# A change to a kernel

A Trainium2 kernel in Tile for eight cores. Each change is traced through the code before it is run; then its result is given, and at the end why.

## The inputs

From the reference program:

~~~python
kernel_name = 'mk_recurrent_d2_jaxref_r8_68408b'
~~~

The reference program's inputs, by name, type and shape, before any split over the cores:

~~~text
L0_attn_x: bfloat16 [1, 2048, 128]
L0_attn_kernel: bfloat16 [3, 16, 128, 64]
L0_attn_WO: bfloat16 [1, 1024, 128]
L0_ffn_W1: bfloat16 [512, 128]
L0_ffn_b1: bfloat16 [512]
L0_ffn_W2: bfloat16 [128, 512]
L0_ffn_b2: bfloat16 [128]
L1_attn_qkv_w: bfloat16 [3072, 128]
L1_attn_out_w: bfloat16 [128, 1024]
L1_attn_bias_p: bfloat16 [16, 1, 1]
L1_attn_bias_a: bfloat16 [16, 1, 1]
L1_attn_rope_freqs: bfloat16 [32]
L1_ffn_Wr: bfloat16 [128, 8]
L1_ffn_br: bfloat16 [8]
L1_ffn_ln_g: bfloat16 [128]
L1_ffn_ln_b: bfloat16 [128]
L1_ffn_W1: bfloat16 [8, 128, 512]
L1_ffn_b1: bfloat16 [8, 512]
L1_ffn_W2: bfloat16 [8, 512, 128]
L1_ffn_b2: bfloat16 [8, 128]
~~~

## The kernel

This version passes the check below. Lines that stand in the diff are not repeated here, as marked.

~~~python
import math
import concourse.bass as bass
from concourse import mybir
F32 = mybir.dt.float32
BF = mybir.dt.bfloat16
HF = mybir.dt.float16
I32 = mybir.dt.int32
AF = mybir.ActivationFunctionType
OP = mybir.AluOpType
AX = mybir.AxisListType
EPS = 1e-5
TWO_PI = 2.0 * math.pi
C1 = 6.28125
C2 = TWO_PI - C1
MAGIC = 12582912.0
PI_LO = 3.1415925
NCH = 4
GROUPS = [list(range(8))]
def input_shard_spec():
    cores = ("core_a", "core_b", "hbm")
    return {
        "L0_attn_kernel": (None, cores, None, None),
        "L1_attn_bias_p": (cores, None, None),
        "L1_attn_bias_a": (cores, None, None),
    }
def kernel(tc, ins, outs):
# ... lines 27 to 33 stand in the diff
    es = ExitStack()
    with es:
        sb = es.enter_context(tc.sbuf_pool(name="sb", bufs=1))
        wk = es.enter_context(tc.sbuf_pool(name="wk", bufs=2))
# ... lines 38 to 50 stand in the diff
                out=xt[c][:], in_=x_in[0, c * 512 : (c + 1) * 512, :].rearrange("(p a) d -> p a d", a=4)
            )
            if c == 0:
                w0 = T([128, 3, 2, 64], BF, "w0")
                nc.sync.dma_start(out=w0[:], in_=ins["L0_attn_kernel"][:].rearrange("c h m d -> m c h d"))
                prow = T([1, 4], BF, "prow")
                nc.scalar.dma_start(out=prow[:, 0:2], in_=ins["L1_attn_bias_p"][:].rearrange("h a b -> (a b) h"))
                nc.scalar.dma_start(out=prow[:, 2:4], in_=ins["L1_attn_bias_a"][:].rearrange("h a b -> (a b) h"))
                frow = T([1, 32], BF, "frow")
                nc.scalar.dma_start(out=frow[:], in_=ins["L1_attn_rope_freqs"][:].rearrange("(o f) -> o f", o=1))
        w1n = T([128, 4, 128], BF, "w1n")
        nc.sync.dma_start(out=w1n[:], in_=ins["L0_ffn_W1"][:].rearrange("(ft p) e -> p ft e", p=128))
        w2n = T([128, 512], BF, "w2n")
        nc.sync.dma_start(out=w2n[:], in_=ins["L0_ffn_W2"][:, :])
        fb1 = T([1, 512], BF, "fb1")
# ... lines 66 to 71 stand in the diff
                out=xo[64 * (c % 2) : 64 * (c % 2) + 64, c // 2, :], in_=x_in[0, bass.ds(pid * 64 + c * 512, 64), :]
            )
        qw = T([128, 3, 128], BF, "qw")
        for s in range(3):
            nc.sync.dma_start(out=qw[:, s, :], in_=ins["L1_attn_qkv_w"][bass.ds(pid * 128 + s * 1024, 128), :])
        wo0 = T([128, 8, 128], BF, "wo0")
        wo_v = ins["L0_attn_WO"][0].rearrange("(d r hl) m -> hl d r m", r=8, hl=2)
        for hl in range(2):
            nc.sync.dma_start(out=wo0[hl * 64 : (hl + 1) * 64, :, :], in_=wo_v[hl])
        ow = T([128, 1024], BF, "ow")
        nc.sync.dma_start(out=ow[:], in_=ins["L1_attn_out_w"][:, :])
        wr = T([128, 8], BF, "wr")
        nc.sync.dma_start(out=wr[:], in_=ins["L1_ffn_Wr"][:, :])
        br = T([1, 8], BF, "br")
        nc.sync.dma_start(out=br[:], in_=ins["L1_ffn_br"][:].rearrange("(o f) -> o f", o=1))
        gb = T([1, 256], BF, "gb")
        nc.sync.dma_start(out=gb[:, 0:128], in_=ins["L1_ffn_ln_g"][:].rearrange("(o f) -> o f", o=1))
        nc.sync.dma_start(out=gb[:, 128:256], in_=ins["L1_ffn_ln_b"][:].rearrange("(o f) -> o f", o=1))
        mw1 = T([128, 8, 512], BF, "mw1")
        nc.sync.dma_start(out=mw1[:], in_=ins["L1_ffn_W1"][:].rearrange("e d f -> d e f"))
        mb1 = T([8, 512], BF, "mb1")
        nc.sync.dma_start(out=mb1[:], in_=ins["L1_ffn_b1"][:, :])
        mw2 = T([128, 4, 8, 128], BF, "mw2")
        for ft in range(4):
            nc.sync.dma_start(
                out=mw2[:, ft], in_=ins["L1_ffn_W2"][:, ft * 128 : (ft + 1) * 128, :].rearrange("e p d -> p e d")
            )
# ... lines 99 to 120 stand in the diff
        G.iota(posa_i[:, 0:32], pattern=[[64, 32]], base=0, channel_multiplier=0)
# ... lines 122 to 167 stand in the diff
        V0 = T([128, 16, 2, 65], HF, "V0")
# ... lines 169 to 183 stand in the diff
                V.bn_stats(out=st[:], in_=xt[c][:, a, :])
# ... lines 185 to 213 stand in the diff
            tmp = wk.tile([128, 2], F32, name="tern_tmp")
            V.tensor_copy(out=abh[:, 0:1], in_=ab[:])
            V.tensor_sub(out=tmp[:, 0:1], in0=ab[:], in1=abh[:, 0:1])
# ... lines 217 to 222 stand in the diff
            th = wk.tile([128, 2], F32, name="tern_th")
# ... lines 224 to 264 stand in the diff
                    f = 2 * k + j
# ... lines 266 to 272 stand in the diff
                    PE.matmul(py[:, 0:128], lhsT=hT[:, f, b * 128 : (b + 1) * 128], rhs=w2T[:, f, :], start=(f == 0), stop=False)
# ... lines 274 to 280 stand in the diff
        wrf = T([128, 8], F32, "wrf")
        brf = T([1, 8], F32, "brf")
        gcol = T([128, 2], F32, "gcol")
        iota8 = T([128, 8], F32, "iota8")
        sel = T([8, 8, 128], BF, "sel")
        Cc = T([128, 2048], F32, "Cc")
        Ss = T([128, 2048], F32, "Ss")
        def l1_weights():
            pt = misc(BF)
            for s in range(3):
                PE.transpose(pt[:, s * 128 : (s + 1) * 128], qw[:, s, :], identb[:])
            V.tensor_copy(out=qwT[:], in_=pt[:, 0:384].rearrange("m (s f) -> m s f", s=3))
            v4 = pt[:, 0:256].rearrange("m (s h two d) -> m (s h) two d", s=2, h=2, two=2)
# ... lines 294 to 311 stand in the diff
            for q in range(4):
                V.tensor_scalar(out=ssin[q * 32 : (q + 1) * 32], in0=sc_t[q * 32 : (q + 1) * 32, 0], scalar1=(-1.0, 1.0)[q % 2],
                                scalar2=None, op0=OP.mult)
        def rope_tables(c):
            ca = sc_t[:, 1, 8 * c : 8 * c + 8].unsqueeze(2).to_broadcast([128, 8, 64])
            sa = sc_t[:, 0, 8 * c : 8 * c + 8].unsqueeze(2).to_broadcast([128, 8, 64])
            ssa = ssin[:, 8 * c : 8 * c + 8].unsqueeze(2).to_broadcast([128, 8, 64])
            cb = sc_t[:, 1, 32:96].unsqueeze(1).to_broadcast([128, 8, 64])
            sb_ = sc_t[:, 0, 32:96].unsqueeze(1).to_broadcast([128, 8, 64])
            ssb = ssin[:, 32:96].unsqueeze(1).to_broadcast([128, 8, 64])
            cs = slice(c * 512, (c + 1) * 512)
            t1 = wk.tile([128, 8, 64], F32, name="rt1")
            cv = Cc[:, cs].rearrange("p (a b) -> p a b", a=8)
            sv = Ss[:, cs].rearrange("p (a b) -> p a b", a=8)
            G.tensor_tensor(out=cv, in0=ca, in1=cb, op=OP.mult)
            G.tensor_tensor(out=t1[:], in0=sa, in1=sb_, op=OP.mult)
            G.tensor_tensor(out=cv, in0=cv, in1=t1[:], op=OP.subtract)
            t2 = wk.tile([128, 8, 64], F32, name="rt2")
            G.tensor_tensor(out=sv, in0=ssa, in1=cb, op=OP.mult)
            G.tensor_tensor(out=t2[:], in0=ca, in1=ssb, op=OP.mult)
# ... lines 332 to 351 stand in the diff
            for h in range(2):
                for qt in range(4):
                    PE.matmul(accs[h][:, qt, :], lhsT=e[:, h, qt * 128 : (qt + 1) * 128], rhs=Vm[:, t, h, :],
                              start=(t == 0 and qt == 0), stop=(t == 15 and qt == 3))
        def finish(L, qc):
# ... lines 357 to 372 stand in the diff
        shared = [t[:] for t in orecv[0] + orecv[1] + xg + fin]
        cc = es.enter_context(tc.collective(replica_groups=GROUPS, shared_outs=shared, sems=16))
        sem_i = [0]
        def a2a(dst, src):
            s = cc.sems[sem_i[0]]
            sem_i[0] += 1
            inc = cc.remote_dma_broadcast_einops(dst[:], src[:], remote_sem=s, rearrange="R p S f -> S p R f")
            cc.wait_inc(s, inc, acquire=[dst[:]])
        def ag(dst, src):
            s = cc.sems[sem_i[0]]
            sem_i[0] += 1
            inc = cc.remote_dma_broadcast_einops(dst[:], src, remote_sem=s, repeat="R p f -> S p R f")
            cc.wait_inc(s, inc, acquire=[dst[:]])
        x1 = T([128, 2, 128], F32, "x1")
        xn1 = T([128, 2, 128], F32, "xn1")
        mv1 = T([128, 2, 2], F32, "mv1")
        rs1 = T([128, 2], F32, "rs1")
        xn1T = T([128, 2, 128], F32, "xn1T")
        g1 = T([128, 2, 128], F32, "g1")
# ... lines 392 to 398 stand in the diff
        def combine0(c):
            b, rows = c // 2, slice(64 * (c % 2), 64 * (c % 2) + 64)
            pp = out_proj(0, c)
            t = wk.tile([128, 128], F32, name="cmb")
            V.tensor_mul(out=t[rows], in0=pp, in1=g0[rows, b, :])
            V.tensor_add(out=x1[rows, b, :], in0=t[rows], in1=xo[rows, b, :])
            st = wk.tile([128, 6], F32, name="st1")
            V.bn_stats(out=st[rows], in_=x1[rows, b, :])
            V.bn_aggr(out=mv1[rows, b, :], in_=st[rows])
# ... lines 408 to 448 stand in the diff
            PE.matmul(pl[:, 0:8], lhsT=onesf[:], rhs=brf[:], start=False, stop=True)
            lg = wk.tile([128, 8], F32, name="lg")
            V.tensor_copy(out=lg[:], in_=pl[:, 0:8])
# ... lines 452 to 470 stand in the diff
            V.tensor_copy(out=ohT[:], in_=po[0:8, 0:128])
            v2 = wk.tile([128, 2], F32, name="v2")
            V.tensor_mul(out=v2[:, 0:1], in0=rs1[:, b : b + 1], in1=rs1[:, b : b + 1])
# ... lines 474 to 485 stand in the diff
                for j in range(4):
# ... lines 487 to 500 stand in the diff
                for f in range(4):
                    PE.matmul(py[:], lhsT=hr[:, f, :], rhs=mw2[:, f, 4 * k : 4 * k + 4, :], start=(f == 0), stop=(f == 3))
                for j in range(4):
                    e = 4 * k + j
                    if e == 0:
                        V.tensor_scalar(out=ya[:], in0=py[:, 0:128], scalar1=oh[:, 0:1], scalar2=None, op0=OP.mult)
# ... lines 507 to 516 stand in the diff
            pp = out_proj(1, c)
            t = wk.tile([128, 128], F32, name="cmb")
            V.tensor_mul(out=t[rows], in0=pp, in1=g1[rows, b, :])
            xf = wk.tile([64, 128], BF, name="xf")
# ... lines 521 to 562 stand in the diff
~~~

## The check

Each version is built for the chip and then run in the instruction-level simulator with its race detector on. The run must end, and the outputs must be finite and agree with the reference within bounds. A version can fail by a data race, a semaphore race, a deadlock, NaN or inf, wrong values, a read of memory that it has not written, or a refusal by the build. The simulator fills memory that was never written with NaN and refuses most reads of bytes that still belong to an earlier tile. Tile gives a tile its slot at its first write; tiles of one tag take their slots in the order in which the code first writes them, while other ready work may be reordered; a deadlock over slots is found when the kernel is built.

## Change 1, to the kernel above

~~~diff
--- before.py
+++ after.py
@@ -27,7 +27,6 @@
     nc = tc.nc
     out = outs[0]
     x_in = ins["L0_attn_x"]
-    pid = nc.sync.partition_id()
     V, A, G, PE = nc.vector, nc.scalar, nc.gpsimd, nc.tensor
     fdram = nc.dram_tensor("bias_rows", [2, 4096], BF)
     from contextlib import ExitStack
@@ -38,13 +37,14 @@
         ep = es.enter_context(tc.sbuf_pool(name="ep", bufs=4))
         ps_s = es.enter_context(tc.tile_pool(name="ps_s", bufs=2, space=bass.MemoryType.PSUM))
         ps_a = es.enter_context(tc.tile_pool(name="ps_a", bufs=1, space=bass.MemoryType.PSUM))
-        ps_m = es.enter_context(tc.tile_pool(name="ps_m", bufs=2, space=bass.MemoryType.PSUM))
+        ps_m = es.enter_context(tc.tile_pool(name="ps_m", bufs=1, space=bass.MemoryType.PSUM))
+        es.enter_context(tc.manual_schedule())
         def T(shape, dt, name):
             return sb.tile(shape, dt, name=name)
-        def misc(dt=F32):
+        def misc(dt=F32, track="b"):
             if dt != F32:
-                return ps_m.tile([128, 1024], dt, name="misc_b", tag="misc")
-            return ps_m.tile([128, 512], F32, name="misc", tag="misc")
+                return ps_m.tile([128, 1024], dt, name="misc_h" + track, tag="misc" + track)
+            return ps_m.tile([128, 512], F32, name="misc" + track, tag="misc" + track)
         xt = [T([128, 4, 128], BF, f"xt{c}") for c in range(NCH)]
         for c in range(NCH):
             nc.sync.dma_start(
@@ -66,6 +66,7 @@
         nc.sync.dma_start(out=fb1[:], in_=ins["L0_ffn_b1"][:].rearrange("(o f) -> o f", o=1))
         fb2 = T([1, 128], BF, "fb2")
         nc.sync.dma_start(out=fb2[:], in_=ins["L0_ffn_b2"][:].rearrange("(o f) -> o f", o=1))
+        pid = nc.sync.partition_id()
         xo = T([128, 2, 128], BF, "xo")
         for c in range(NCH):
             nc.sync.dma_start(
@@ -99,22 +100,21 @@
         mb2 = T([8, 128], BF, "mb2")
         nc.sync.dma_start(out=mb2[:], in_=ins["L1_ffn_b2"][:, :])
         identb = T([128, 128], BF, "identb")
+        identh = T([128, 128], HF, "identh")
+        identf = T([128, 128], F32, "identf")
+        half = T([128, 16], F32, "half")
+        onesb = T([1, 256], BF, "onesb")
+        onesh = T([1, 256], HF, "onesh")
+        onesf = T([1, 128], F32, "onesf")
+        allone = T([128, 128], BF, "allone")
         V.memset(identb[:], 0.0)
+        V.memset(onesb[:], 1.0)
+        V.memset(half[:], -0.5)
+        V.memset(onesh[:], 1.0)
+        V.memset(onesf[:], 1.0)
+        V.memset(allone[:], 1.0)
         G.affine_select(out=identb[:], in_=identb[:], pattern=[[-1, 128]], base=0, channel_multiplier=1,
                         compare_op=OP.not_equal, fill=1.0)
-        identh = T([128, 128], HF, "identh")
-        V.tensor_copy(out=identh[:], in_=identb[:])
-        half = T([128, 16], F32, "half")
-        V.memset(half[:], -0.5)
-        onesb = T([1, 256], BF, "onesb")
-        V.memset(onesb[:], 1.0)
-        onesh = T([1, 256], HF, "onesh")
-        V.memset(onesh[:], 1.0)
-        onesf = T([1, 128], F32, "onesf")
-        V.memset(onesf[:], 1.0)
-        identf = T([128, 128], F32, "identf")
-        allone = T([128, 128], BF, "allone")
-        V.memset(allone[:], 1.0)
         dist_i = T([128, 32], I32, "dist_i")
         G.iota(dist_i[:], pattern=[[1, 32]], base=-2047, channel_multiplier=32)
         posa_i = T([128, 96], I32, "posa_i")
@@ -122,46 +122,46 @@
         G.iota(posa_i[:, 32:96], pattern=[[1, 64]], base=0, channel_multiplier=0)
         iota8_i = T([128, 8], I32, "iota8_i")
         G.iota(iota8_i[:], pattern=[[1, 8]], base=0, channel_multiplier=0)
-        pm = misc()
-        PE.matmul(pm[:, 0:4], lhsT=onesb[:, 0:128], rhs=prow[:], start=True, stop=True)
-        frow4 = T([1, 4, 32], BF, "frow4")
-        V.tensor_copy(out=frow4[:], in_=frow[:].unsqueeze(1).to_broadcast([1, 4, 32]))
-        PE.matmul(pm[:, 4:5], lhsT=frow4[:].rearrange("o a f -> o (a f)"), rhs=onesb[:, 0:1], start=True, stop=True)
-        pab = T([128, 8], F32, "pab")
-        V.tensor_copy(out=pab[:, 0:5], in_=pm[:, 0:5])
-        V.tensor_scalar(out=pab[:, 0:2], in0=pab[:, 0:2], scalar1=0.01, scalar2=-1.0, op0=OP.max, op1=OP.mult)
-        V.tensor_scalar(out=pab[:, 2:4], in0=pab[:, 2:4], scalar1=0.01, scalar2=None, op0=OP.max)
+        V.tensor_copy(out=identh[:], in_=identb[:])
         dist = T([128, 32], F32, "dist")
         dist_f = T([128, 32], F32, "dist_f")
         V.tensor_copy(out=dist_f[:], in_=dist_i[:])
         V.scalar_tensor_tensor(out=dist[:], in0=dist_f[:], scalar=-1.0, in1=dist_f[:], op0=OP.mult, op1=OP.max)
+        frow4 = T([1, 4, 32], BF, "frow4")
+        V.tensor_copy(out=frow4[:], in_=frow[:].unsqueeze(1).to_broadcast([1, 4, 32]))
+        pm = misc()
+        PE.matmul(pm[:, 0:4], lhsT=onesb[:, 0:128], rhs=prow[:], start=True, stop=True)
+        PE.matmul(pm[:, 4:5], lhsT=frow4[:].rearrange("o a f -> o (a f)"), rhs=onesb[:, 0:1], start=True, stop=True)
+        pab = T([128, 8], F32, "pab")
+        V.tensor_copy(out=pab[:, 4:5], in_=pm[:, 4:5])
+        V.tensor_scalar(out=pab[:, 0:4], in0=pm[:, 0:4], scalar1=0.01, scalar2=None, op0=OP.max)
         kb = T([128, 2, 32], F32, "kb")
         frw = T([128, 2, 32], BF, "frw")
         for h in range(2):
             A.activation(kb[:, h, :], dist[:], AF.Ln, scale=pab[:, 2 + h : 3 + h], bias=1.0)
+        V.tensor_scalar(out=pab[:, 0:2], in0=pab[:, 0:2], scalar1=-1.0, scalar2=None, op0=OP.mult)
         ang = T([128, 96], F32, "ang")
-        V.tensor_copy(out=ang[:], in_=posa_i[:])
-        V.tensor_scalar(out=ang[:], in0=ang[:], scalar1=pab[:, 4:5], scalar2=None, op0=OP.mult)
         rk = T([128, 2, 96], F32, "rk")
         rr = T([128, 2, 96], F32, "rr")
         sc_t = T([128, 2, 96], F32, "sc_t")
-        for k in range(2):
-            V.tensor_scalar(out=rk[:, k], in0=ang[:], scalar1=1.0 / TWO_PI, scalar2=0.25 * k, op0=OP.mult, op1=OP.add)
-        V.tensor_scalar(out=rk[:], in0=rk[:], scalar1=MAGIC, scalar2=None, op0=OP.add)
-        V.tensor_scalar(out=rk[:], in0=rk[:], scalar1=MAGIC, scalar2=None, op0=OP.subtract)
-        angb = ang[:].unsqueeze(1).to_broadcast([128, 2, 96])
-        V.scalar_tensor_tensor(out=rr[:], in0=rk[:], scalar=-C1, in1=angb, op0=OP.mult, op1=OP.add)
-        V.scalar_tensor_tensor(out=rr[:], in0=rk[:], scalar=-C2, in1=rr[:], op0=OP.mult, op1=OP.add)
-        V.tensor_scalar(out=rr[:, 1], in0=rr[:, 1], scalar1=math.pi / 2, scalar2=None, op0=OP.add)
-        V.tensor_scalar(out=rr[:], in0=rr[:], scalar1=PI_LO, scalar2=-PI_LO, op0=OP.min, op1=OP.max)
-        A.activation(sc_t[:], rr[:], AF.Sin)
-        for h in range(2):
-            A.activation(frw[:, h, :], kb[:, h, :], AF.Exp, scale=pab[:, h : h + 1])
-            nc.sync.dma_start(out=fdram[h].rearrange("(p j) -> p j", j=32), in_=frw[:, h, :])
+        def angles():
+            W = G
+            W.tensor_scalar(out=ang[:], in0=posa_i[:], scalar1=pab[:, 4:5], scalar2=None, op0=OP.mult)
+            for k in range(2):
+                W.tensor_scalar(out=rk[:, k], in0=ang[:], scalar1=1.0 / TWO_PI, scalar2=0.25 * k, op0=OP.mult, op1=OP.add)
+            W.tensor_scalar(out=rk[:], in0=rk[:], scalar1=MAGIC, scalar2=None, op0=OP.add)
+            W.tensor_scalar(out=rk[:], in0=rk[:], scalar1=MAGIC, scalar2=None, op0=OP.subtract)
+            angb = ang[:].unsqueeze(1).to_broadcast([128, 2, 96])
+            for cst in (C1, C2):
+                W.tensor_scalar(out=rr[:], in0=rk[:], scalar1=cst, scalar2=None, op0=OP.mult)
+                W.tensor_tensor(out=rk2[:], in0=(angb if cst == C1 else rk2[:]), in1=rr[:], op=OP.subtract)
+            W.tensor_scalar(out=rk2[:, 1], in0=rk2[:, 1], scalar1=math.pi / 2, scalar2=None, op0=OP.add)
+            W.tensor_scalar(out=rr[:], in0=rk2[:], scalar1=PI_LO, scalar2=-PI_LO, op0=OP.min, op1=OP.max)
+            A.activation(sc_t[:], rr[:], AF.Sin)
+            for h in range(2):
+                A.activation(frw[:, h, :], kb[:, h, :], AF.Exp, scale=pab[:, h : h + 1])
+        rk2 = T([128, 2, 96], F32, "rk2")
         TB = T([128, 2, 3968], BF, "TB")
-        for h in range(2):
-            nc.sync.dma_start(out=TB[:, h, :], in_=bass.AP(fdram, h * 4096, [[1, 128], [1, 3968]]))
-        V.tensor_copy(out=identf[:], in_=identb[:])
         xnT = T([128, 2048], HF, "xnT")
         Q0 = T([128, 2048], HF, "Q0")
         K0 = T([128, 2048], HF, "K0")
@@ -169,15 +169,13 @@
         Q1 = T([128, 2048], BF, "Q1")
         K1 = T([128, 2048], BF, "K1")
         V1 = T([128, 16, 2, 65], BF, "V1")
-        G.memset(V0[:, :, :, 64:65], 1.0)
-        G.memset(V1[:, :, :, 64:65], 1.0)
         def rstd_of(var, n, tag):
             ve = wk.tile([128, n], F32, name="ve_" + tag)
             V.tensor_scalar(out=ve[:], in0=var, scalar1=EPS, scalar2=None, op0=OP.add)
             rs = wk.tile([128, n], F32, name="rs_" + tag)
             G.tensor_tensor(out=rs[:], in0=ve[:], in1=half[:, 0:n], op=OP.pow)
             return rs
-        def l0_chunk(c):
+        def l0_norm(c):
             mv = wk.tile([128, 4, 2], F32, name="mv0")
             for a in range(4):
                 st = wk.tile([128, 6], F32, name="st0", bufs=4)
@@ -185,29 +183,32 @@
                 V.bn_aggr(out=mv[:, a, :], in_=st[:])
             rs = rstd_of(mv[:, :, 1], 4, "l0")
             xn = wk.tile([128, 4, 128], HF, name="xn0")
+            W = V if c == 0 else G
             for a in range(4):
-                V.tensor_scalar(out=xn[:, a, :], in0=xt[c][:, a, :], scalar1=mv[:, a, 0:1], scalar2=rs[:, a : a + 1],
+                W.tensor_scalar(out=xn[:, a, :], in0=xt[c][:, a, :], scalar1=mv[:, a, 0:1], scalar2=rs[:, a : a + 1],
                                 op0=OP.subtract, op1=OP.mult)
-            pt = misc(HF)
+            return xn
+        def l0_t(c, xn):
+            cs = slice(c * 512, (c + 1) * 512)
+            pt = misc(HF, "a")
             for a in range(4):
                 PE.transpose(pt[:, a * 128 : (a + 1) * 128], xn[:, a, :], identh[:])
-            cs = slice(c * 512, (c + 1) * 512)
             ev = A.copy if c == 0 else V.tensor_copy
             ev(out=xnT[:, cs].rearrange("d (p a) -> d p a", a=4),
                in_=pt[:, 0:512].rearrange("d (a p) -> d p a", a=4))
-            pq = misc()
-            PE.matmul(pq[:], lhsT=w0[:, 0], rhs=xnT[:, cs], start=True, stop=True)
-            pk = misc()
-            PE.matmul(pk[:], lhsT=w0[:, 1], rhs=xnT[:, cs], start=True, stop=True)
-            V.tensor_copy(out=Q0[:, cs], in_=pq[:])
-            ev(out=K0[:, cs], in_=pk[:])
-            pv = misc()
+        def l0_proj(c, which, track, ev):
+            cs = slice(c * 512, (c + 1) * 512)
+            p = misc(F32, track)
+            PE.matmul(p[:], lhsT=w0[:, which], rhs=xnT[:, cs], start=True, stop=True)
+            ev(out=(Q0, K0)[which][:, cs], in_=p[:])
+        def l0_v(c, track):
+            pv = misc(F32, track)
             for a in range(4):
                 PE.matmul(pv[:, a * 128 : (a + 1) * 128], lhsT=xnT[:, c * 512 + a * 128 : c * 512 + (a + 1) * 128],
                           rhs=w0[:, 2], start=True, stop=True)
             V.tensor_copy(out=V0[:, 4 * c : 4 * c + 4, :, 0:64],
                           in_=pv[:].rearrange("t (a h d) -> t a h d", a=4, h=2))
-        def ternary(src, n_elem, name):
+        def ternary(src, n_elem, wT):
             ab = wk.tile([128, 1], F32, name="tern_ab")
             V.tensor_reduce(out=ab[:], in_=src, axis=AX.X, op=OP.add, apply_absolute_value=True)
             abh = wk.tile([128, 3], BF, name="tern_abh")
@@ -217,6 +218,7 @@
             V.tensor_copy(out=abh[:, 1:2], in_=tmp[:, 0:1])
             V.tensor_sub(out=tmp[:, 1:2], in0=tmp[:, 0:1], in1=abh[:, 1:2])
             V.tensor_copy(out=abh[:, 2:3], in_=tmp[:, 1:2])
+            yield
             pt = misc()
             for k in range(3):
                 PE.matmul(pt[:, 0:1], lhsT=allone[:], rhs=abh[:, k : k + 1], start=(k == 0), stop=(k == 2))
@@ -224,41 +226,47 @@
             V.tensor_scalar(out=th[:, 0:1], in0=pt[:, 0:1], scalar1=1.0 / n_elem, scalar2=1e-8, op0=OP.mult, op1=OP.max)
             V.tensor_scalar(out=th[:, 1:2], in0=th[:, 0:1], scalar1=-0.5, scalar2=None, op0=OP.mult)
             V.tensor_scalar(out=th[:, 0:1], in0=th[:, 0:1], scalar1=0.5, scalar2=None, op0=OP.mult)
+            yield
             neg = wk.tile([128, 512], BF, name="tern_neg")
             pos = wk.tile([128, 512], BF, name="tern_pos")
             V.tensor_scalar(out=neg[:], in0=src, scalar1=th[:, 1:2], scalar2=None, op0=OP.is_lt)
             V.tensor_scalar(out=pos[:], in0=src, scalar1=th[:, 0:1], scalar2=None, op0=OP.is_gt)
             V.tensor_sub(out=pos[:], in0=pos[:], in1=neg[:])
+            yield
             pw = misc(BF)
             for k in range(4):
                 PE.transpose(pw[:, k * 128 : (k + 1) * 128], pos[:, k * 128 : (k + 1) * 128], identb[:])
-            wT = T([128, 4, 128], BF, name)
             V.tensor_copy(out=wT[:], in_=pw[:, 0:512].rearrange("e (k f) -> e k f", k=4))
-            return wT
+            yield
         g0 = T([128, 2, 128], F32, "g0")
         def silu_into(dst, z):
             th = wk.tile([128, 128], F32, name="silu_t")
             A.activation(th[:], z, AF.Tanh, scale=0.5)
             V.tensor_scalar(out=th[:], in0=th[:], scalar1=0.5, scalar2=0.5, op0=OP.mult, op1=OP.add)
             V.tensor_mul(out=dst, in0=th[:], in1=z)
+        w1T = T([128, 4, 128], BF, "w1T")
+        w2T = T([128, 4, 128], BF, "w2T")
         def ffn0():
-            w1T = ternary(w1n[:].rearrange("p f e -> p (f e)"), 65536.0, "w1T")
-            w2T = ternary(w2n[:], 65536.0, "w2T")
             mv = wk.tile([128, 2, 2], F32, name="mvo")
             for b in range(2):
                 st = wk.tile([128, 6], F32, name="sto")
                 V.bn_stats(out=st[:], in_=xo[:, b, :])
                 V.bn_aggr(out=mv[:, b, :], in_=st[:])
             rs = rstd_of(mv[:, :, 1], 2, "own")
+            yield
             xno = wk.tile([128, 2, 128], HF, name="xno")
-            pt = misc(HF)
             for b in range(2):
                 V.tensor_scalar(out=xno[:, b, :], in0=xo[:, b, :], scalar1=mv[:, b, 0:1], scalar2=rs[:, b : b + 1],
                                 op0=OP.subtract, op1=OP.mult)
+            yield
+            pt = misc(HF)
+            for b in range(2):
                 PE.transpose(pt[:, b * 128 : (b + 1) * 128], xno[:, b, :], identh[:])
             xoT = T([128, 256], HF, "xoT")
             V.tensor_copy(out=xoT[:], in_=pt[:, 0:256])
-            hT = T([128, 4, 256], HF, "hT")
+            yield
+            yield from ternary(w1n[:].rearrange("p f e -> p (f e)"), 65536.0, w1T)
+            hp = T([128, 4, 256], F32, "hp")
             for k in range(2):
                 ph = misc()
                 for j in range(2):
@@ -266,7 +274,13 @@
                     PE.matmul(ph[:, j * 256 : (j + 1) * 256], lhsT=w1T[:, f, :], rhs=xoT[:], start=True, stop=False)
                     PE.matmul(ph[:, j * 256 : (j + 1) * 256], lhsT=fb1[:, f * 128 : (f + 1) * 128], rhs=onesh[:],
                               start=False, stop=True)
-                A.activation(hT[:, 2 * k : 2 * k + 2, :], ph[:].rearrange("p (j t) -> p j t", j=2), AF.Gelu)
+                V.tensor_copy(out=hp[:, 2 * k : 2 * k + 2, :], in_=ph[:].rearrange("p (j t) -> p j t", j=2))
+                yield
+            yield
+            hT = T([128, 4, 256], HF, "hT")
+            A.activation(hT[:], hp[:], AF.Gelu)
+            yield
+            yield from ternary(w2n[:], 65536.0, w2T)
             for b in range(2):
                 py = misc()
                 for f in range(4):
@@ -274,7 +288,9 @@
                 PE.matmul(py[:, 0:128], lhsT=onesh[:, 0:128], rhs=fb2[:], start=False, stop=True)
                 z = wk.tile([128, 128], F32, name="z0")
                 V.tensor_copy(out=z[:], in_=py[:, 0:128])
+                yield
                 silu_into(g0[:, b, :], z[:])
+                yield
         qwT = T([128, 3, 128], BF, "qwT")
         qwTs = T([128, 2, 128], BF, "qwTs")
         owT = T([128, 8, 128], BF, "owT")
@@ -294,18 +310,22 @@
             o4 = qwTs[:].rearrange("m s (h two d) -> m (s h) two d", h=2, two=2)
             V.tensor_copy(out=o4[:, :, 0, :], in_=v4[:, :, 1, :])
             V.tensor_copy(out=o4[:, :, 1, :], in_=v4[:, :, 0, :])
+            yield
             for k in range(2):
                 pt = misc(BF)
                 for j in range(4):
                     PE.transpose(pt[:, j * 128 : (j + 1) * 128], ow[:, (4 * k + j) * 128 : (4 * k + j + 1) * 128], identb[:])
                 V.tensor_copy(out=owT[:, 4 * k : 4 * k + 4, :], in_=pt[:, 0:512].rearrange("f (j m) -> f j m", j=4))
+                yield
             V.tensor_copy(out=wrf[:], in_=wr[:])
             V.tensor_copy(out=brf[:], in_=br[:])
             pg = misc()
             for k in range(2):
                 PE.matmul(pg[:, k : k + 1], lhsT=gb[:, k * 128 : (k + 1) * 128], rhs=onesb[:, 0:1], start=True, stop=True)
             V.tensor_copy(out=gcol[:], in_=pg[:, 0:2])
+            yield
             V.tensor_copy(out=iota8[:], in_=iota8_i[:])
+            V.tensor_copy(out=identf[:], in_=identb[:])
             V.tensor_copy(out=sel[:], in_=identb[0:8, 0:8].unsqueeze(2).to_broadcast([8, 8, 128]))
         ssin = T([128, 96], F32, "ssin")
         def rope_prep():
@@ -332,20 +352,31 @@
             G.tensor_tensor(out=sv, in0=sv, in1=t2[:], op=OP.add)
         accs = [None, None]
         Rall = T([128, 8, 2, 4], F32, "Rall")
-        def unit(L, qc, t):
-            Qm, Km, Vm = (Q0, K0, V0) if L == 0 else (Q1, K1, V1)
+        def score(u):
+            L, qc, t = u
+            Qm, Km = (Q0, K0) if L == 0 else (Q1, K1)
             s = ps_s.tile([128, 2, 512], F32, name="score")
             for h in range(2):
                 hp = slice(h * 64, (h + 1) * 64)
                 PE.matmul(s[:, h, :], lhsT=Km[hp, t * 128 : (t + 1) * 128], rhs=Qm[hp, qc * 512 : (qc + 1) * 512],
                           start=True, stop=True)
-            e = ep.tile([128, 2, 512], HF if L == 0 else BF, name=f"e{L}", tag="e", bufs=6)
+            return s
+        def expo(u, s):
+            L = u[0]
+            e = ep.tile([128, 2, 512], HF if L == 0 else BF, name=f"e{L}", tag="e", bufs=5)
             A.activation(e[:], s[:], AF.Exp, scale=(1.0 / 65536.0 if L == 0 else 0.125))
-            if L == 1:
-                e2 = ep.tile([128, 2, 512], BF, name="em", bufs=6)
-                x0 = qc * 512 - t * 128 + 1920
-                V.tensor_tensor(out=e2[:], in0=e[:], in1=TB[:, :, x0 : x0 + 512], op=OP.mult)
-                e = e2
+            return e
+        def biased(u, e):
+            L, qc, t = u
+            if L == 0:
+                return e
+            e2 = ep.tile([128, 2, 512], BF, name="em", bufs=5)
+            x0 = qc * 512 - t * 128 + 1920
+            V.tensor_tensor(out=e2[:], in0=e[:], in1=TB[:, :, x0 : x0 + 512], op=OP.mult)
+            return e2
+        def av(u, e):
+            L, qc, t = u
+            Vm = V0 if L == 0 else V1
             if t == 0:
                 accs[0] = ps_a.tile([128, 4, 65], F32, name="acc0")
                 accs[1] = ps_a.tile([128, 4, 65], F32, name="acc1")
@@ -357,16 +388,18 @@
             dt, ident = (HF, identh) if L == 0 else (BF, identb)
             on = wk.tile([128, 4, 128], dt, name=f"on{L}")
             for h in range(2):
+                V.reciprocal(out=Rall[:, 4 * L + qc, h, :], in_=accs[h][:, :, 64])
+            for h in range(2):
                 R = Rall[:, 4 * L + qc, h, :]
-                V.reciprocal(out=R, in_=accs[h][:, :, 64])
                 V.tensor_tensor(out=on[:, :, h * 64 : (h + 1) * 64], in0=accs[h][:, :, 0:64],
                                 in1=R.unsqueeze(2).to_broadcast([128, 4, 64]), op=OP.mult)
-            pt = misc(dt)
+            yield
+            pt = misc(dt, "a")
             for qt in range(4):
                 PE.transpose(pt[:, qt * 128 : (qt + 1) * 128], on[:, qt, :], ident[:])
             os_ = wk.tile([128, 8, 64], dt, name=f"osend{L}")
             V.tensor_copy(out=os_[:], in_=pt[:, 0:512].rearrange("f (r i) -> f r i", r=8))
-            return os_
+            a2a(orecv[L][qc], os_)
         orecv = [[T([128, 8, 64], HF if L == 0 else BF, f"or{L}{c}") for c in range(NCH)] for L in range(2)]
         xg = [T([128, 8, 64], BF, f"xg{c}") for c in range(NCH)]
         fin = [T([64, 8, 128], BF, f"fin{c}") for c in range(NCH)]
@@ -392,7 +425,7 @@
         def out_proj(L, c):
             o = 64 * (c % 2)
             w = wo0 if L == 0 else owT
-            pp = misc()
+            pp = misc(F32, "a")
             for r in range(8):
                 PE.matmul(pp[o : o + 64, 0:128], lhsT=orecv[L][c][:, r, :], rhs=w[:, r, :], start=(r == 0), stop=(r == 7))
             return pp[o : o + 64, 0:128]
@@ -408,41 +441,44 @@
             ve = wk.tile([128, 1], F32, name="ve1")
             V.tensor_scalar(out=ve[rows], in0=mv1[rows, b, 1:2], scalar1=EPS, scalar2=None, op0=OP.add)
             G.tensor_tensor(out=rs1[rows, b : b + 1], in0=ve[rows], in1=half[rows, 0:1], op=OP.pow)
+            yield
             V.tensor_scalar(out=xn1[rows, b, :], in0=x1[rows, b, :], scalar1=mv1[rows, b, 0:1],
                             scalar2=rs1[rows, b : b + 1], op0=OP.subtract, op1=OP.mult)
-            pt = misc()
+            yield
+            pt = misc(F32, "a")
             PE.transpose(pt[:, 0:64], xn1[rows, b, :], identf[rows, rows])
             xs = wk.tile([128, 64], BF, name="xs")
             V.tensor_copy(out=xs[:], in_=pt[:, 0:64])
             ag(xg[c], xs[:])
             V.tensor_copy(out=xn1T[:, b, rows], in_=pt[:, 0:64])
+            yield
         def l1_proj(c):
             cs = slice(c * 512, (c + 1) * 512)
             xr = xg[c][:].rearrange("d r i -> d (r i)")
             xv = wk.tile([128, 4, 128], BF, name="xv")
             G.tensor_copy(out=xv[:], in_=xr.rearrange("d (a p) -> d a p", p=128)[:, :, ::-1])
-            for s, dst in ((1, K1), (0, Q1)):
-                p1 = misc()
+            def qk(s, dst):
+                p1 = misc(F32, "a")
                 PE.matmul(p1[:], lhsT=qwT[:, s, :], rhs=xr, start=True, stop=True)
                 m1 = wk.tile([128, 512], BF, name="m1")
                 V.tensor_tensor(out=m1[:], in0=p1[:], in1=Cc[:, cs], op=OP.mult)
-                p2 = misc()
+                yield
+                p2 = misc(F32, "a")
                 PE.matmul(p2[:], lhsT=qwTs[:, s, :], rhs=xr, start=True, stop=True)
                 m2 = wk.tile([128, 512], BF, name="m2")
                 V.tensor_tensor(out=m2[:], in0=p2[:], in1=Ss[:, cs], op=OP.mult)
-                dv = dst[:, cs]
-                if s == 1:
-                    dv = dv.rearrange("f (a p) -> f a p", p=128)[:, :, ::-1]
-                    V.tensor_tensor(out=dv, in0=m1[:].rearrange("f (a p) -> f a p", p=128),
-                                    in1=m2[:].rearrange("f (a p) -> f a p", p=128), op=OP.add)
-                else:
-                    V.tensor_tensor(out=dv, in0=m1[:], in1=m2[:], op=OP.add)
-            pv = misc()
+                dv = dst[:, cs].rearrange("f (a p) -> f a p", p=128)
+                V.tensor_tensor(out=(dv[:, :, ::-1] if s == 1 else dv), in0=m1[:].rearrange("f (a p) -> f a p", p=128),
+                                in1=m2[:].rearrange("f (a p) -> f a p", p=128), op=OP.add)
+                yield
+            yield from qk(1, K1)
+            pv = misc(F32, "a")
             for a in range(4):
-                PE.matmul(pv[:, a * 128 : (a + 1) * 128], lhsT=xv[:, a, :], rhs=qwT[:, 2, :],
-                          start=True, stop=True)
+                PE.matmul(pv[:, a * 128 : (a + 1) * 128], lhsT=xv[:, a, :], rhs=qwT[:, 2, :], start=True, stop=True)
             V.tensor_copy(out=V1[:, 4 * c : 4 * c + 4, :, 0:64],
                           in_=pv[:].rearrange("t (a h d) -> t a h d", a=4, h=2))
+            yield
+            yield from qk(0, Q1)
         def moe(b):
             pl = misc()
             PE.matmul(pl[:, 0:8], lhsT=xn1T[:, b, :], rhs=wrf[:], start=True, stop=False)
@@ -452,19 +488,24 @@
             mx = wk.tile([128, 4], F32, name="mx")
             V.reduce_max(out=mx[:, 0:1], in_=lg[:], axis=AX.X)
             V.tensor_scalar(out=mx[:, 1:2], in0=mx[:, 0:1], scalar1=-1.0, scalar2=None, op0=OP.mult)
+            yield
             ex = wk.tile([128, 8], F32, name="ex")
             A.activation(ex[:], lg[:], AF.Exp, bias=mx[:, 1:2])
+            yield
             V.reduce_sum(out=mx[:, 2:3], in_=ex[:], axis=AX.X)
             gate = wk.tile([128, 1], F32, name="gate")
             V.reciprocal(out=gate[:], in_=mx[:, 2:3])
+            yield
             eq = wk.tile([128, 8], F32, name="eq")
             V.tensor_scalar(out=eq[:], in0=lg[:], scalar1=mx[:, 0:1], scalar2=None, op0=OP.is_equal)
             V.scalar_tensor_tensor(out=eq[:], in0=eq[:], scalar=-8.0, in1=iota8[:], op0=OP.mult, op1=OP.add)
             V.tensor_reduce(out=mx[:, 3:4], in_=eq[:], axis=AX.X, op=OP.min)
             oh = wk.tile([128, 8], F32, name="oh")
             V.tensor_scalar(out=oh[:], in0=eq[:], scalar1=mx[:, 3:4], scalar2=None, op0=OP.is_equal)
+            yield
             ohb = wk.tile([128, 8], BF, name="ohb")
             V.tensor_copy(out=ohb[:], in_=oh[:])
+            yield
             po = misc(BF)
             PE.transpose(po[0:8, 0:128], ohb[:], identb[:])
             ohT = wk.tile([8, 128], BF, name="ohT")
@@ -474,12 +515,15 @@
             V.tensor_mul(out=v2[:, 0:1], in0=v2[:, 0:1], in1=mv1[:, b, 1:2])
             V.tensor_scalar(out=v2[:, 0:1], in0=v2[:, 0:1], scalar1=EPS, scalar2=None, op0=OP.add)
             G.tensor_tensor(out=v2[:, 1:2], in0=v2[:, 0:1], in1=half[:, 0:1], op=OP.pow)
+            yield
             xb = wk.tile([128, 128], BF, name="xb")
             V.tensor_scalar(out=xb[:], in0=xn1[:, b, :], scalar1=v2[:, 1:2], scalar2=None, op0=OP.mult)
+            yield
             pt = misc(BF)
             PE.transpose(pt[:, 0:128], xb[:], identb[:])
             xl = wk.tile([128, 128], BF, name="xl")
             V.tensor_scalar(out=xl[:], in0=pt[:, 0:128], scalar1=gcol[:, 0:1], scalar2=gcol[:, 1:2], op0=OP.mult, op1=OP.add)
+            yield
             xm = wk.tile([128, 8, 128], BF, name="xm")
             for k in range(2):
                 pb = misc()
@@ -487,14 +531,18 @@
                     PE.matmul(pb[:, j * 128 : (j + 1) * 128], lhsT=sel[:, 4 * k + j, :], rhs=ohT[:], start=True, stop=True)
                 V.tensor_tensor(out=xm[:, 4 * k : 4 * k + 4, :], in0=pb[:].rearrange("p (j t) -> p j t", j=4),
                                 in1=xl[:].unsqueeze(1).to_broadcast([128, 4, 128]), op=OP.mult)
+                yield
+            yield
             ph = misc()
             for f in range(4):
                 fs = slice(f * 128, (f + 1) * 128)
                 for e in range(8):
                     PE.matmul(ph[:, fs], lhsT=mw1[:, e, fs], rhs=xm[:, e, :], start=(e == 0), stop=False)
                 PE.matmul(ph[:, fs], lhsT=mb1[:, fs], rhs=ohT[:], start=False, stop=True)
+                yield
             hr = wk.tile([128, 4, 128], BF, name="hr")
             V.tensor_scalar(out=hr[:], in0=ph[:].rearrange("p (f t) -> p f t", f=4), scalar1=0.0, scalar2=None, op0=OP.max)
+            yield
             ya = wk.tile([128, 128], F32, name="ya")
             for k in range(2):
                 py = misc()
@@ -507,10 +555,15 @@
                     else:
                         V.scalar_tensor_tensor(out=ya[:], in0=py[:, j * 128 : (j + 1) * 128], scalar=oh[:, e : e + 1],
                                                in1=ya[:], op0=OP.mult, op1=OP.add)
+                    if j % 2:
+                        yield
+            yield
             pb2 = misc()
             PE.matmul(pb2[:, 0:128], lhsT=ohT[:], rhs=mb2[:], start=True, stop=True)
             V.tensor_add(out=ya[:], in0=ya[:], in1=pb2[:, 0:128])
+            yield
             V.tensor_scalar(out=ya[:], in0=ya[:], scalar1=gate[:], scalar2=None, op0=OP.mult)
+            yield
             silu_into(g1[:, b, :], ya[:])
         def combine1(c):
             b, rows = c // 2, slice(64 * (c % 2), 64 * (c % 2) + 64)
@@ -521,42 +574,103 @@
             V.tensor_add(out=t[rows], in0=t[rows], in1=x1[rows, b, :])
             V.tensor_copy(out=xf[:], in_=t[rows])
             ag(fin[c], xf[:])
+            yield
             nc.sync.dma_start(out=out[0, c * 512 : (c + 1) * 512, :].rearrange("(r i) d -> i r d", r=8), in_=fin[c][:])
-        for c in range(NCH):
-            l0_chunk(c)
-            for t in range(4 * c, 4 * c + 4):
-                unit(0, 0, t)
-        rope_prep()
-        rope_tables(0)
-        ffn0()
-        l1_weights()
-        for qc in range(1, NCH):
-            rope_tables(qc)
-        a2a(orecv[0][0], finish(0, 0))
-        for qc in range(1, NCH):
-            for t in range(16):
-                unit(0, qc, t)
-                if t == 4:
-                    combine0(qc - 1)
-                if t == 7:
-                    l1_proj(qc - 1)
-                if t == 9 and qc == 2:
-                    moe(0)
-            a2a(orecv[0][qc], finish(0, qc))
-        for t in range(12):
-            unit(1, 0, t)
-            if t == 2:
-                combine0(3)
-            if t == 4:
-                l1_proj(3)
-        for t in range(12, 16):
-            unit(1, 0, t)
-        moe(1)
-        a2a(orecv[1][0], finish(1, 0))
-        for qc in range(1, NCH):
-            for t in range(16):
-                unit(1, qc, t)
-                if t == 6:
-                    combine1(qc - 1)
-            a2a(orecv[1][qc], finish(1, qc))
-        combine1(3)
+        G.memset(V0[:, :, :, 64:65], 1.0)
+        xn_c = l0_norm(0)
+        l0_t(0, xn_c)
+        l0_proj(0, 0, "a", V.tensor_copy)
+        l0_proj(0, 1, "b", A.copy)
+        angles()
+        for h in range(2):
+            nc.sync.dma_start(out=fdram[h].rearrange("(p j) -> p j", j=32), in_=frw[:, h, :])
+        for h in range(2):
+            nc.sync.dma_start(out=TB[:, h, :], in_=bass.AP(fdram, h * 4096, [[1, 128], [1, 3968]]))
+        def load_rest(c):
+            xn = l0_norm(c)
+            yield
+            l0_t(c, xn)
+            yield
+            l0_proj(c, 1, "a", V.tensor_copy)
+            l0_v(c, "b")
+            yield
+        def prologue_rest():
+            for c in range(1, NCH):
+                yield from load_rest(c)
+            for c in range(1, NCH):
+                l0_proj(c, 0, "a", V.tensor_copy)
+                yield
+        def pool_work():
+            G.memset(V1[:, :, :, 64:65], 1.0)
+            rope_prep()
+            for qc in range(NCH):
+                rope_tables(qc)
+                yield
+        def waits(n):
+            for _ in range(n):
+                yield
+        def chain0(c):
+            yield from finish(0, c)
+            yield from waits(3)
+            yield from combine0(c)
+            yield from waits(2)
+            yield from l1_proj(c)
+        def chain1(c):
+            yield from finish(1, c)
+            yield from waits(3)
+            yield from combine1(c)
+        units = [(L, qc, t) for L in range(2) for qc in range(NCH) for t in range(16)]
+        tracks = {"a": [], "b": [], "c": []}
+        def pump():
+            for q in tracks.values():
+                while q:
+                    try:
+                        next(q[0])
+                        break
+                    except StopIteration:
+                        q.pop(0)
+        l0_v(0, "a")
+        tracks["a"].append(prologue_rest())
+        tracks["c"].append(pool_work())
+        pend = []
+        hold = 0
+        sc_next = score(units[0])
+        prev = None
+        n = 0
+        while n < len(units) or pend or prev:
+            if n < len(units):
+                s_cur = sc_next
+                if n + 1 < len(units):
+                    sc_next = score(units[n + 1])
+                e = expo(units[n], s_cur)
+                cur = (n, units[n], e)
+            else:
+                cur = None
+            if prev:
+                pend.append((prev[0], prev[1], biased(prev[1], prev[2])))
+            prev = cur
+            done = 0
+            while pend and done < 2 and not hold:
+                k, u, e2 = pend[0]
+                if u[0] == 1 and k + 2 > n and n < len(units):
+                    break
+                av(u, e2)
+                pend.pop(0)
+                done += 1
+                if u[2] == 15:
+                    tracks["a"].append((chain0 if u[0] == 0 else chain1)(u[1]))
+                    hold = 2
+                    break
+            if hold:
+                hold -= 1
+            if n == 16:
+                tracks["b"].append(ffn0())
+                tracks["b"].append(l1_weights())
+            if n == 50:
+                tracks["b"].append(moe(0))
+            if n == 80:
+                tracks["b"].append(moe(1))
+            pump()
+            n += 1
+        while any(tracks.values()):
+            pump()
~~~

### Trace

1. Hunks in order.
 - `pid` is read after the first loads.
 - `ps_m` goes to `bufs=1`, with tags `misca` and `miscb`; `tc.manual_schedule()` is entered.
 - Constants are regrouped; `identf` loses its early copy from `identb`.
 - The `pab` clamp now reads PSUM; the angle work moves into `angles()` on GpSimd, with the new tile `rk2`.
 - The `V0`/`V1` ones memsets move; `l0_chunk` splits into `l0_norm`, `l0_t`, `l0_proj`, `l0_v`.
 - `ternary`, `ffn0`, `l1_weights`, `finish`, `combine0`, `l1_proj`, `moe` and `combine1` become generators; `w1T`, `w2T` are allocated outside and `hp` is new.
 - `unit` splits into `score`, `expo`, `biased`, `av`; tags `e` and `em` drop to 5 buffers.
 - The straight driver becomes a 128-unit loop with tracks a, b, c and `pump()`.

2. PSUM space. `score` is 2·512·4 = 4096 B, two banks, times 2 buffers: 4 banks. `acc0` and `acc1` are 4·65·4 = 1040 B each, one bank each: 2. `misca` and `miscb`: 2. The total is 8 of 8, so it fits.

3. `pab` and angles. Columns 0:4 are maxed with 0.01; the `Ln` activations read columns 2 and 3; columns 0:2 are then multiplied by -1.0 before the `Exp` in `angles()` reads them. `rk2` is created before `angles()` is called. The two-pass form gives rk2 = ang - C1·rk, then rk2 - C2·rk, the same reduction as before. GpSimd touches only SBUF here: `posa_i`, `pab`, `ang`, `rk`, `rr`, `rk2`. Legal, and the values are unchanged.

4. Does layer 0 have its K and Q chunks in time? A pump runs at the end of each iteration n, one step per track. `load_rest(1)`: norm at pump 0, transpose at 1, `K0` and `V0` at 2. Chunk 2 gets K at pump 5, chunk 3 at pump 8. `score(units[n + 1])` for t=4, 8, 12 is issued at n=3, 7, 11, each later. `Q0` chunks 1 to 3 come at pumps 9, 10, 11; unit 16 is scored at n=15. The generator ends at pump 12. Closed by these counts.

5. Does `finish` read the right accumulators? Unit 15 enters `pend` and gets its `av` at n=16. There `tracks["a"].append(...)` runs, `hold = 2`, then it drops to 1. At n=17 no `av` runs; at n=18 units 16 and 17 do, creating new `acc` tiles. Track a is empty, so `finish(0,0)` runs its reads of `accs` at pump 16, before n=18. For layer 1, unit 79 has its `av` at n=81 by `k + 2 > n`, and the next start is n=83. `chain0(3)` is long finished by then. Safe.

6. Schedule of `chain0(0)`, appended at n=16.
 - pump 16: first part of `finish`, to its yield.
 - pump 17: transposes and `a2a`, then the first yield of `waits(3)`.
 - pumps 18, 19: the second and third yields.
 - pump 20: `combine0(0)` up to its first yield.
 - pump 21: `xn1`; pump 22: transpose with `identf`, `ag`, `xn1T`.
 - pumps 23, 24: `waits(2)`.
 - pump 25: `l1_proj(0)` starts; `K1` at 26, `V1` at 27, `Q1` at 29.
 For qc=3 the same runs from 64: `K1` chunk 3 is at pump 74, and unit 76 is scored at n=75, so that edge holds.

7. Who writes what `combine0(0)` reads at pump 20? It issues `V.tensor_mul(out=t[rows], in0=pp, in1=g0[rows, b, :])` with b=0. `g0` is written only by `silu_into(g0[:, b, :], z[:])` in `ffn0`. That generator is appended `if n == 16:` to track b. Its steps:
 - 16 statistics, 17 `xno`, 18 `xoT`;
 - 19 to 22 the four steps of `ternary` for `w1T`;
 - 23 and 24 the two `hp` halves, 25 the bare yield, 26 `Gelu`;
 - 27 to 30 `ternary` for `w2T`;
 - 31 `z` for b=0, 32 `silu_into` for b=0, 33 and 34 for b=1.
 So `g0[:, 0]` is first written at pump 32, twelve iterations after its read. Could a track advance faster? `pump` does `next(q[0])` then `break`, one step each. Could an earlier line write `g0`? `g0 = T([128, 2, 128], F32, "g0")` only allocates; the old driver ran `ffn0()` to the end before the first `combine0`. Nothing closes this.

8. Could dependency tracking repair the order? It follows accesses in program order: a read traced before the write has no producer to wait for, and the later write is only ordered after that read. Under the manual order all of this is on VectorE's stream, read first. So the read meets bytes of `g0` that no instruction has written.

9. The same pattern elsewhere. `identf` is now written only at the end of `l1_weights`, queued behind `ffn0` on track b. `l1_weights` begins at pump 35. `combine0(0)` uses `identf[rows, rows]` at pump 22. Likewise `qwT` and `qwTs` are written at pump 35, while `l1_proj(0)` reads `qwT[:, s, :]` at pump 25. These are two further reads of unwritten tiles, later than `g0`.

10. Remaining places. `moe(0)` starts on track b at n=50, when `l1_weights` (five yielding steps or so from 35) is over; it reads `xn1T[:, 0]`, written by chains 0 and 1 at pumps 22 and 38. `moe(1)` at 80 follows `chain0(3)`, whose `xn1T` write is at pump 70. `misc` tiles on one tag are never interleaved, since only one generator of a track is live. `Cc` and `Ss` come from track c, pumps 0 to 3, before pump 25. No fault in these.

11. Weighing. The schedule is Python-static, so the early read of `g0` occurs on every run: no timing can place the write first. NaN would follow from the fill, but the read of the never-written tile is met first, either when the build finds no slot written or when the simulator executes it. The forecast is failure by a read of unwritten memory, at `in1=g0[rows, b, :]` in the first `combine0`, with `identf` and `qwT` behind it.

Verdict before the run: it reads memory that it has not written, or goes out of bounds (chance of passing: 4 in 100).

### Result

The version read memory that it had not written, or went out of bounds.

~~~text
concourse.bass_interp.WorkerFailure: Worker process crashed during simulation: 1 (exit code 1), 2 (exit code 1), 3 (exit code 1), 6 (exit code 1), 7 (exit code 1), 8 (exit code 1)
Worker 1 raised RuntimeError: Attempt to read data for sbuf tensor g0_226 (id: 58) accessed memory that's uninitialized
(The other workers' errors are in this exception's `raised`, and on stderr.)
~~~

## Trying a fix

Steps 7 and 9 found this: the message's uninitialized `g0_226` is the `g0` of step 7, read at pump 20 and first written at pump 32. Step 9's `identf`, `qwT` and `qwTs` share the slip, so track b must start at n=0 and `identf` be filled earlier.

~~~diff
--- before.py
+++ after.py
@@ -124,4 +124,5 @@
         G.iota(iota8_i[:], pattern=[[1, 8]], base=0, channel_multiplier=0)
         V.tensor_copy(out=identh[:], in_=identb[:])
+        V.tensor_copy(out=identf[:], in_=identb[:])
         dist = T([128, 32], F32, "dist")
         dist_f = T([128, 32], F32, "dist_f")
@@ -326,5 +327,4 @@
             yield
             V.tensor_copy(out=iota8[:], in_=iota8_i[:])
-            V.tensor_copy(out=identf[:], in_=identb[:])
             V.tensor_copy(out=sel[:], in_=identb[0:8, 0:8].unsqueeze(2).to_broadcast([8, 8, 128]))
         ssin = T([128, 96], F32, "ssin")
@@ -664,5 +664,5 @@
             if hold:
                 hold -= 1
-            if n == 16:
+            if n == 0:
                 tracks["b"].append(ffn0())
                 tracks["b"].append(l1_weights())
~~~

Shifted by 16 pumps, `g0` for b=0 is written at pump 16 and for b=1 at 18, before pump 20; `qwT` and `qwTs` come at 19, before 25. `identf` would come only at 23, after its use at 22, hence its early copy. Track b now interleaves with `l0_v(c, "b")`, but each `miscb` tile there is consumed within its step. No space is added. A hidden fault in the collective ordering or left-out lines remains possible. Chance of passing: 85 in 100.

The patched version passed the check.

The run confirms that the earlier start and the early `identf` copy together cure the fault; neither was run alone, and the patched version was not run on a chip. "track b must start at n=0" is too strict: with that copy, the counts allow any start up to n=3. The patch gives up running most of `ffn0` beside the units from 16 on. No gate was added, so the count in `waits(3)` remains a place to mend.

## Why change 1 failed

A dependency can protect a read only if its producer is traced earlier; the rule comes from the code and the message. Before the change, the driver called `ffn0()` and `l1_weights()` to their ends before the first `combine0`, and `identf` was copied from `identb` near the start. Those plain calls and that early copy protected the reads.

A chip's output would be harmed: the Trainium skill gives VectorE a strict FIFO queue, so the multiply would use leftover SBUF bytes (not run).

The trace in hindsight. The forecast was right. Step 7 decided it: its pumps 20 and 32 both recount correctly.

Step 9's "two further reads" is an undercount: three more tiles are read early, `identf` at pump 22, `qwT` at 25 and `qwTs` at 26. The patched version writes them at the start, at pump 19 and at pump 19.

Step 10's "only one generator of a track is live" is a false reason: `l0_v(c, "b")` takes `miscb` from a track a generator. In the failing version track b stays empty until `n == 16`; in the patched version the two do alternate, harmlessly, because each such tile is read out within its step. Its "five yielding steps or so" is four yields, the fifth resumption ending the generator at pump 39.

Step 11's doubt between build and simulator is settled: simulation raised it.

To carry over. When straight-line tracing becomes interleaved generators, count for each tile the step of its first write and of its first read; a producer formerly finished by a plain call needs an explicit gate before its consumer, or a placement (an earlier start or a later consumer) that puts the write first by those counts.
